# A change to a kernel

A Trainium2 kernel in Tile. Each change is traced through the code before it is run; then its result is given, and at the end why.

## The inputs

From the reference program:

~~~python
kernel_name = 'mk_adaln_d2_jaxref_r8_9d8ab7'
~~~

The reference program's inputs, by name, type and shape:

~~~text
L0_attn_x: float32 [8, 512, 128]
L0_attn_ln1_w: float32 [128]
L0_attn_ln1_b: float32 [128]
L0_attn_ln2_w: float32 [128]
L0_attn_ln2_b: float32 [128]
L0_attn_q_w: float32 [128, 128]
L0_attn_q_b: float32 [128]
L0_attn_k_w: float32 [128, 128]
L0_attn_k_b: float32 [128]
L0_attn_v_w: float32 [128, 128]
L0_attn_v_b: float32 [128]
L0_attn_o_w: float32 [128, 128]
L0_attn_o_b: float32 [128]
L0_attn_in_proj_w: float32 [128, 512]
L0_attn_conv_w: float32 [256, 4]
L0_attn_conv_b: float32 [256]
L0_attn_x_proj_w: float32 [256, 40]
L0_attn_dt_w: float32 [8, 256]
L0_attn_dt_b: float32 [256]
L0_attn_A_log: float32 [256, 16]
L0_attn_D_param: float32 [256]
L0_attn_ssm_out_w: float32 [256, 128]
L0_attn_mix_weight: float32 [128]
L0_attn_ffn_w1: float32 [128, 512]
L0_attn_ffn_b1: float32 [512]
L0_attn_ffn_w2: float32 [512, 128]
L0_attn_ffn_b2: float32 [128]
L0_ffn_Wr1: float32 [128, 32]
L0_ffn_br1: float32 [32]
L0_ffn_Wr2: float32 [32, 8]
L0_ffn_br2: float32 [8]
L0_ffn_Ws1: float32 [128, 512]
L0_ffn_bs1: float32 [512]
L0_ffn_Ws2: float32 [512, 128]
L0_ffn_bs2: float32 [128]
L0_ffn_We1: float32 [8, 128, 512]
L0_ffn_be1: float32 [8, 512]
L0_ffn_We2: float32 [8, 512, 128]
L0_ffn_be2: float32 [8, 128]
L0_c: float32 [8, 128]
L0_wmod: float32 [128, 768]
L1_attn_Wq: float32 [128, 128]
L1_attn_bq: float32 [128]
L1_attn_Wk: float32 [128, 128]
L1_attn_bk: float32 [128]
L1_attn_Wv: float32 [128, 128]
L1_attn_bv: float32 [128]
L1_ffn_W_r: float32 [128, 128]
L1_ffn_W_k: float32 [128, 128]
L1_ffn_W_v: float32 [128, 128]
L1_ffn_mu_r: float32 [128]
L1_ffn_mu_k: float32 [128]
L1_c: float32 [8, 128]
L1_wmod: float32 [128, 768]
~~~

## The kernel

This version passes the check below. Parts that the changes do not touch are left out, as marked.

~~~python
from contextlib import ExitStack
from itertools import chain
import concourse.bass as bass
import concourse.tile as tile
from concourse import mybir
from concourse._compat import with_exitstack
F32 = mybir.dt.float32
BF16 = mybir.dt.bfloat16
U32 = mybir.dt.uint32
AF = mybir.ActivationFunctionType
ALU = mybir.AluOpType
AX = mybir.AxisListType
PSUM = bass.MemoryType.PSUM
DRAM = bass.MemoryType.DRAM
P = 128
NB = 8
T = 512
NTT = T // P
C = 128
NH, HD = 16, 8
NG = NH // 4
HV = HD + 1
DI, DS, DC, DR = 256, 16, 4, 8
NDI = DI // P
NE = 8
# ... lines 26 to 28 left out
PADS = 65 - NB
NEG = -1.0e30
EPS = 1e-5
MIX, REST, SECOND = range(3)
_VEC = [
    ("ln1_w", 1), ("ln1_b", 1), ("ln2_w", 1), ("ln2_b", 1), ("q_b", NG), ("k_b", NG),
    ("o_b", 1), ("conv_w", NDI * DC), ("conv_b", NDI), ("dt_b", NDI), ("A_log", NDI * DS),
    ("D", NDI), ("mix", 1), ("ffn_b1", NFF), ("ffn_b2", 1), ("br1", 1),
    ("b1", (NE + 1) * NFF), ("b2", NE + 1), ("mu_r", 1), ("mu_k", 1),
]
_WA = [
    ("q", NG * P), ("k", NG * P), ("v", NH * HV), ("o", NG * C), ("in", 2 * DI),
    ("xp", NDI * 80), ("so", NDI * C), ("f1", FF), ("f2", NFF * C), ("r1", 32),
]
# ... lines 43 to 49 stand in the diff
    at, out = 0, {}
    for name, n in spec:
        out[name] = (at, at + n)
        at += n
    return out, at
VEC, NVEC = _cols(_VEC)
# ... lines 56 to 59 left out
MSK, NMSK = _cols(_MASK)
# ... lines 61 to 78 left out
):
    nc = tc.nc
    const = ctx.enter_context(tc.tile_pool(name="const", bufs=1))
    pmm = ctx.enter_context(tc.tile_pool(name="pmm", bufs=3, space=PSUM))
    dram = ctx.enter_context(tc.tile_pool(name="dram", bufs=2, space=DRAM))
    io = ctx.enter_context(tc.tile_pool(name="io", bufs=1))
    lnp = ctx.enter_context(tc.tile_pool(name="lnp", bufs=1))
# ... lines 86 to 93 left out
    wr2_sb = const.tile([32, NE], F32, name="wr2_sb")
# ... lines 95 to 97 left out
    def cv(name, j=0, n=1):
        a, _ = VEC[name]
        return vec_sb[:, a + j : a + j + n]
    def cw(name):
        a, b = WA[name]
        return wa_sb[:, a:b]
    def cc(name):
        a, b = CST[name]
        return cst_sb[:, a:b]
    def crow(name):
        a, b = ROW[name]
# ... lines 109 to 114 stand in the diff
    nc.vector.tensor_copy(ident_b, ident)
    masks_b = const.tile([P, NMSK], BF16, name="masks_b")
    mask_b, maskT_b = (masks_b[:, a:b] for a, b in (MSK["mask"], MSK["maskT"]))
    own = const.tile([P, 10 + NG + NDI * DS + NB], F32, name="own")
    qb_s = own[:, 10 : 10 + NG]
    A_sb = own[:, 10 + NG : 10 + NG + NDI * DS].rearrange("p (c n) -> p c n", c=NDI)
    alpha, beta, ob_a = (own[:, k : k + 1] for k in range(1, 4))
    omu = own[:, 4:6]
    mhalf = own[:, 6:10]
    nc.gpsimd.memset(mhalf, -0.5)
    xT = const.tile([P, NB, T], F32, name="xT")
    def mm_tile(name):
        return pmm.tile([P, 512], F32, tag="mm", name=name)
    mods = []
    with tc.tile_pool(name="modp", bufs=1) as modp:
# ... lines 130 to 132 left out
        for l in range(2):
            wm = modp.tile([P, 6, C], F32, name=f"wm{l}")
            nc.sync.dma_start(out=wm, in_=wmod[l].rearrange("p (j c) -> p j c", j=6))
            ct = modp.tile([P, NB], F32, name=f"ct{l}")
# ... lines 137 to 158 left out
    def mod(l, j, b):
        return mods[l][:, j, b : b + 1]
# ... lines 161 to 171 left out
    def weave(*parts):
        live = []
        for k, (pieces, whole, begin, end) in enumerate(parts):
            live.append([begin, k, iter(pieces), (end - begin) / whole])
        while live:
            part = min(live)
            cost = next(part[2], None)
            if cost is None:
                live.remove(part)
            else:
                part[0] += cost * part[3]
    marks = []
    def mark(ins):
        marks[:] = [ins.ins]
    def paced(pieces):
        pieces, cost = iter(pieces), 0.0
        while cost is not None:
            if marks:
                with tc.issue_after(marks[0]):
                    cost = next(pieces, None)
            else:
                cost = next(pieces, None)
            if cost is not None:
                yield cost
# ... lines 196 to 213 stand in the diff
        for j, (_, lo) in enumerate(blocks):
# ... lines 215 to 221 stand in the diff
        sd = lnp.tile([P, NTT], F32, tag=f"ln_r{lane}", name=f"{name}_r")
# ... lines 223 to 229 stand in the diff
                rps[:, k : lo + P],
                lhsT=sd[:, j : j + 1].to_broadcast([P, P]),
                rhs=ident[:, k - lo :],
                start=True,
                stop=True,
            )
# ... lines 236 to 243 stand in the diff
    NQ = NB // 2
    wb_sb = const.tile([P, NWB], F32, name="wb_sb")
    at2 = []
    def cwb(name):
        lo, hi = WB[name]
        return wb_sb[:, lo:hi]
    def half(k):
        return slice(U * k, U * k + U)
    def attention2(s, at):
        hT = at.tile([P, 2, T], F32, tag="pr", name=f"hT{s}", bufs=2)[:, 0, :]
        yield from layernorm(hT, xT[:, s, :], mod(1, 1, s), mod(1, 0, s), f"lnc{s}", SECOND)
        kv = at.tile([P, NB, 2, C], F32, tag="kv", name=f"kv{s}", bufs=1)
        q = at.tile([P, NQ, C], F32, tag="q2", name=f"q2_{s}", bufs=1)
        bias = crow("qkv_b").unsqueeze(1)
        for i0 in range(0, NB, 2):
            ps = mm_tile(f"kv{s}_{i0}")
            for i in range(2):
                for k in range(2):
                    nc.tensor.matmul(
                        ps[half(k), 2 * C * i : 2 * C * (i + 1)],
                        lhsT=hT[:, (i0 + i) * U : (i0 + i + 1) * U],
                        rhs=cwb("qkv")[:, C:],
                        start=True,
                        stop=True,
                    )
            nc.vector.tensor_add(
                kv[:, i0 : i0 + 2, :, :].rearrange("p i k c -> p i (k c)"),
                ps.rearrange("p (i c) -> p i c", i=2),
                bias[:, :, C:].to_broadcast([P, 2, 2 * C]),
            )
            yield 0.9
        ps = mm_tile(f"q2{s}")
        for i in range(NQ):
            for k in range(2):
                nc.tensor.matmul(
                    ps[half(k), C * i : C * (i + 1)],
                    lhsT=hT[:, (NQ * k + i) * U : (NQ * k + i + 1) * U],
                    rhs=cwb("qkv")[:, :C],
                    start=True,
                    stop=True,
                )
        nc.vector.tensor_add(
            q, ps.rearrange("p (i c) -> p i c", i=NQ), bias[:, :, :C].to_broadcast([P, NQ, C])
        )
        yield 0.9
        yield from paced(attended(s, at, q, kv))
    def attended(s, at, q, kv):
        sc = at.tile([P, NQ, NB, H1], F32, tag="sc", name=f"sc{s}", bufs=1)
        def summed(last):
            i, pr = last
# ... lines 294 to 300 left out
        for i in range(NQ):
            pr = at.tile([P, NB, C], F32, tag="pr", name=f"pr{s}_{i}", bufs=2)
# ... lines 303 to 310 left out
        scale = float(D1) ** -0.5
# ... lines 312 to 317 left out
        nc.scalar.activation(sc, sc, AF.Exp, scale=scale)
        nc.scalar.activation(mx, mx, AF.Exp, scale=-scale)
        sm = at.tile([P, NQ, H1], F32, tag="sm", name=f"sm{s}", bufs=1)
        nc.vector.tensor_reduce(sm, sc.rearrange("p i j h -> p i h j"), AX.X, ALU.add)
        nc.vector.scalar_tensor_tensor(
            sm, mx, float(PADS), sm, op0=ALU.mult, op1=ALU.add
# ... lines 324 to 326 left out
        ao = at.tile([P, NQ, C], F32, tag="ao", name=f"ao1_{s}", bufs=1)
        def gathered(last):
            i, pr = last
            nc.vector.tensor_reduce(ao[:, i, :], pr.rearrange("p j c -> p c j"), AX.X, ALU.add)
        last = None
        for i in range(NQ):
            pr = at.tile([P, NB, C], F32, tag="pr", name=f"pv{s}_{i}", bufs=2)
            s4 = [P, NB, H1, D1]
            nc.gpsimd.tensor_mul(
                pr.rearrange("p j (h d) -> p j h d", d=D1),
                kv[:, :, 1, :].rearrange("p j (h d) -> p j h d", d=D1),
                sc[:, i, :, :].unsqueeze(3).to_broadcast(s4),
            )
            if last:
                gathered(last)
# ... lines 342 to 347 stand in the diff
                out=kept[NQ * k : NQ * (k + 1)].rearrange("i u c -> u i c"), in_=ao[half(k)]
            )
        at2.append(kept)
    def load_x(b):
        xin = io.tile([P, NTT, C], F32, tag="xio", name=f"xin{b}")
        nc.sync.dma_start(out=xin, in_=x[b].rearrange("(j p) c -> p j c", p=P))
        ps = mm_tile(f"xT{b}")
        for j in range(NTT):
            nc.tensor.transpose(ps[:, j * P : (j + 1) * P], xin[:, j, :], ident)
        nc.scalar.copy(xT[:, b, :], ps)
    with ExitStack() as l0:
# ... lines 359 to 362 left out
        ssm = l0.enter_context(tc.tile_pool(name="ssm", bufs=2))
        wk = l0.enter_context(tc.tile_pool(name="wk", bufs=2))
        a2 = l0.enter_context(tc.tile_pool(name="a2", bufs=2))
        mpad = const.tile([P, NTT, 4, 32], F32, name="mpad")
        nc.gpsimd.memset(mpad, 0.0)
        def quadrant(i):
            return slice(32 * i, 32 * i + 32)
        def attention(b):
            h, xn = ready[b]
            va = act.tile([P, NTT, NH * HV + 32 - HV], F32, tag="va", name=f"va{b}", bufs=2)
            nc.gpsimd.memset(va[:, :, NH * HV :], 0.0)
            for j0 in range(0, NTT, 2):
                ps = mm_tile(f"v{b}_{j0}")
                for j in range(2):
                    nc.tensor.matmul(
                        ps[:, j * NH * HV : (j + 1) * NH * HV],
                        lhsT=xn[:, (j0 + j) * P : (j0 + j + 1) * P],
                        rhs=cw("v"),
# ... lines 381 to 383 left out
                nc.vector.tensor_add(
                    va[:, j0 : j0 + 2, : NH * HV],
                    ps[:, : 2 * NH * HV].rearrange("p (j c) -> p j c", j=2),
                    crow("v_b").unsqueeze(1).to_broadcast([P, 2, NH * HV]),
                )
                yield 0.6
            qTs, kTs, sums, avs = {}, {}, {}, {}
            def projections(g):
                ps = mm_tile(f"q{b}_{g}")
                nc.tensor.matmul(
                    ps, lhsT=cw("q")[:, g * P : (g + 1) * P], rhs=xn, start=True, stop=True
                )
                qT = act.tile([P, T], F32, tag="qT", name=f"qT{b}_{g}", bufs=2)
                nc.scalar.activation(qT, ps, AF.Identity, bias=qb_s[:, g : g + 1], scale=qscale)
                yield 0.9
                ps = mm_tile(f"k{b}_{g}")
                nc.tensor.matmul(
# ... lines 401 to 447 stand in the diff
                    nc.tensor.transpose(
                        ps[:, qi * P : (qi + 1) * P],
                        mpad[:, qi, :, :].rearrange("p i d -> p (i d)"),
                        ident,
                    )
                mark(nc.vector.tensor_add(qTs[g], qTs[g], ps))
# ... lines 454 to 486 stand in the diff
                a = sums.pop(g)
                dps = mm_tile(f"den{b}_{g}")
                for j in range(NTT):
                    nc.tensor.matmul(
                        dps[:, 4 * j : 4 * j + 4],
# ... lines 492 to 496 left out
                rd = wk.tile([P, NTT * 4], F32, tag="rd", name=f"rd{b}_{g}")
                nc.vector.reciprocal(rd, dps[:, : NTT * 4])
                yield 0.9
                rps = mm_tile(f"rb{b}_{g}")
                for j in range(NTT):
                    for i in range(4):
                        nc.tensor.matmul(
                            rps[quadrant(i), j * P : (j + 1) * P],
                            lhsT=rd[:, 4 * j + i : 4 * j + i + 1].to_broadcast([P, 32]),
                            rhs=ident,
                            start=True,
                            stop=True,
# ... lines 509 to 544 stand in the diff
            for c in range(NDI):
                ps = mm_tile(f"xs{b}_{c}")
                nc.tensor.matmul(
                    ps, lhsT=cw("in")[:, c * P : (c + 1) * P], rhs=xn, start=True, stop=True
                )
                t = act.tile([P, T], F32, tag=f"xc{c}", name=f"xc{b}_{c}")
                nc.vector.tensor_scalar(
                    t, ps, cv("conv_w", c * DC + DC - 1), cv("conv_b", c), ALU.mult, ALU.add
                )
                for j in range(1, DC):
                    nc.vector.scalar_tensor_tensor(
                        t[:, j:],
                        ps[:, : T - j],
                        cv("conv_w", c * DC + DC - 1 - j),
                        t[:, j:],
                        op0=ALU.mult,
                        op1=ALU.add,
                    )
                xc.append(t)
                yield 0.9
            for c in range(NDI):
                ps = mm_tile(f"z{b}_{c}")
# ... lines 567 to 580 left out
            for c in range(NDI):
                nc.tensor.matmul(
                    ps[:80, :],
                    lhsT=cw("xp")[:, c * 80 : (c + 1) * 80],
                    rhs=xc[c],
# ... lines 586 to 588 left out
            xd = wk.tile([80, T], F32, tag="xd", name=f"xd_sb{b}", bufs=1)
            nc.scalar.copy(xd, ps[:80, :])
# ... lines 591 to 595 left out
            for c in range(NDI):
                ps = mm_tile(f"dt{b}_{c}")
# ... lines 598 to 600 left out
                    rhs=xd[0:DR, :],
                    start=True,
                    stop=True,
                )
                e = wk.tile([P, T], F32, tag="th", name=f"dte{b}_{c}")
# ... lines 606 to 612 stand in the diff
                nc.vector.scalar_tensor_tensor(e, w, -1.0, e, op0=ALU.add, op1=ALU.subtract)
                nc.gpsimd.tensor_sub(u, u, e)
                dt.append(u)
                dtx.append(w)
                yield 0.9
            yield 0.9
            for c in range(NDI):
                nc.scalar.activation(dtx[c], dtx[c], AF.Ln)
                nc.gpsimd.tensor_add(dt[c], dt[c], dtx[c])
                nc.gpsimd.tensor_mul(dtx[c], dt[c], xc[c])
            inputs[b] = xc, zs, bc, dt, dtx
        def ssm_scan(b, h, xc, zs, bc, dt, dtx):
            NN = 2
            units = [(n0, c) for n0 in range(0, DS, NN) for c in range(NDI)]
            das, bcs, summed = {}, {}, []
            def decays(n0, c):
                da = ssm.tile([P, NN, T], F32, tag="da", name=f"da{b}_{n0}_{c}", bufs=4)
                for n in range(NN):
                    nc.scalar.activation(
                        da[:, n, :], dt[c], AF.Exp, scale=A_sb[:, c, n0 + n : n0 + n + 1]
                    )
                das[n0, c] = da
            def add(n0, c, hs):
# ... lines 636 to 645 left out
            for u, (n0, c) in enumerate(units):
                if c == 0:
                    bcs = [
                        ssm.tile([P, NN, T], F32, tag=f"bc{k}", name=f"bc{b}_{n0}_{k}")
# ... lines 650 to 657 left out
                da = das.pop((n0, c))
# ... lines 659 to 676 left out
            for c in range(NDI):
                nc.gpsimd.tensor_mul(xc[c], xc[c], zs[c])
                yield 0.5
            yield 0.5
            ps = mm_tile(f"so{b}")
            for c in range(NDI):
                nc.tensor.matmul(
                    ps,
                    lhsT=cw("so")[:, c * C : (c + 1) * C],
                    rhs=xc[c],
# ... lines 687 to 689 left out
            nc.vector.scalar_tensor_tensor(h, ps, beta, h, op0=ALU.mult, op1=ALU.add)
            yield 1.0
        def head(b):
            load_x(b)
            yield 0.5
            h = act.tile([P, T], F32, tag="h", name=f"h{b}", bufs=3)
            yield from layernorm(h, xT[:, b, :], mod(0, 1, b), mod(0, 0, b), f"lna{b}", MIX)
            xn = act.tile([P, T], F32, tag="xn", name=f"xn{b}", bufs=2)
            yield from layernorm(xn, h, cv("ln1_w"), cv("ln1_b"), f"ln1{b}", MIX)
# ... lines 699 to 705 stand in the diff
                nc.tensor.matmul(
                    ps, lhsT=cw("f1")[:, m * P : (m + 1) * P], rhs=h2, start=True, stop=True
                )
                t = wk.tile([P, T], F32, tag="hid", name=f"hid{b}_{m}", bufs=4)
                nc.scalar.activation(t, ps, AF.Gelu, bias=cv("ffn_b1", m))
                hid.append(t)
            yield 3.4
            ps = mm_tile(f"f2{b}")
            for m in range(NFF):
                nc.tensor.matmul(
                    ps,
                    lhsT=cw("f2")[:, m * C : (m + 1) * C],
                    rhs=hid[m],
                    start=(m == 0),
                    stop=(m == NFF - 1),
                )
            nc.vector.scalar_tensor_tensor(h, ps, cv("ffn_b2"), h, op0=ALU.add, op1=ALU.add)
            nc.vector.scalar_tensor_tensor(
                xT[:, b, :], h, mod(0, 2, b), xT[:, b, :], op0=ALU.mult, op1=ALU.add
# ... lines 725 to 731 stand in the diff
            nc.tensor.matmul(ps[:32, :], lhsT=cw("r1"), rhs=hm, start=True, stop=True)
            r1 = wk.tile([32, T], F32, tag="tr", name=f"r1_sb{b}", bufs=1)
            nc.scalar.activation(r1, ps[:32, :], AF.Relu, bias=cv("br1")[:32])
            yield 0.9
            ps = mm_tile(f"lg{b}")
            for j in range(NTT):
                nc.tensor.matmul(
                    ps[:, j * NE : (j + 1) * NE],
# ... lines 740 to 744 left out
            sh = [P, NTT, NE]
            def wide(t):
                return t.unsqueeze(2).to_broadcast(sh)
            def over(t):
                return t.unsqueeze(1).to_broadcast(sh)
            lg = wk.tile(sh, F32, tag="lg", name=f"lg_sb{b}", bufs=1)
            nc.vector.tensor_add(
                lg, ps[:, : NTT * NE].rearrange("p (j e) -> p j e", j=NTT), over(crow("br2"))
            )
            st = wk.tile([P, 6, NTT], F32, tag="rst", name=f"rst{b}")
# ... lines 755 to 793 left out
        def experts(b, hm, we):
            acc = wk.tile([P, T], F32, tag="moe", name=f"moe{b}", bufs=1)
            wd = None
            for e in range(NE + 1):
                we1 = wk.tile([P, FF], F32, tag="we1", name=f"we1{b}_{e}")
                nc.sync.dma_start(out=we1, in_=w1[:, e, :])
                we2 = wk.tile([P, NFF, C], F32, tag="we2", name=f"we2{b}_{e}")
# ... lines 801 to 826 left out
                if e:
                    nc.vector.scalar_tensor_tensor(
                        wb, ps, cv("b2", e), wb, op0=ALU.add, op1=ALU.mult
                    )
                    nc.gpsimd.tensor_add(acc, acc, wb)
                else:
                    nc.vector.tensor_scalar(acc, ps, cv("b2", 0), None, ALU.add)
                yield 3.4
            nc.vector.scalar_tensor_tensor(
                xT[:, b, :], acc, mod(0, 5, b), xT[:, b, :], op0=ALU.mult, op1=ALU.add
            )
        ready, inputs, routed = {}, {}, {}
        nc.sync.dma_start(out=wb_sb, in_=wb)
        def finish(b, h):
            yield from tail(b, h)
            yield from experts(b, *routed.pop(b))
        def some(pieces, n):
            for _ in range(n):
                cost = next(pieces, None)
                if cost is None:
                    break
# ... lines 848 to 862 stand in the diff
                    parts.append((attention2(b - 2, a2), 23.4, 0.0, 1.0))
# ... lines 864 to 872 stand in the diff
            pl1 = l0.enter_context(tc.tile_pool(name="pl1", bufs=5, space=PSUM))
# ... lines 874 to 884 stand in the diff
            def eights(i):
                return xT[:, i, :].rearrange("p (u s) -> p s u", s=NB)
            def rows(t):
# ... lines 888 to 898 stand in the diff
                nc.tensor.matmul(ps, lhsT=cwb("k"), rhs=t[1], start=True, stop=True)
                nc.vector.tensor_scalar(t[1], ps, 0.0, None, ALU.max)
                nc.scalar.activation(t[1], t[1], AF.Square)
                ps = l1_tile(f"cr{name}")[:, :n]
                nc.tensor.matmul(ps, lhsT=cwb("r"), rhs=t[0], start=True, stop=True)
                nc.scalar.activation(r, ps, AF.Tanh, scale=0.5)
                yield 1.8
                ps = l1_tile(f"cv{name}")[:, :n]
                nc.tensor.matmul(ps, lhsT=cwb("v"), rhs=t[1], start=True, stop=True)
                nc.vector.scalar_tensor_tensor(r, r, 1.0, ps, op0=ALU.add, op1=ALU.mult)
                yield 0.9
            def stored(name, r, n, o, outs):
                ps = l1_tile(f"oT{name}")
                for j in range(n):
                    nc.tensor.transpose(
                        ps[:, j * P : (j + 1) * P], r[:, j * P : (j + 1) * P], ident
                    )
# ... lines 916 to 930 stand in the diff
                    nc.tensor.transpose(ps[:, j * P : (j + 1) * P], ai[:, j, :], ident)
                nc.tensor.transpose(ps[:, N - U : N], ai[:U, LAST // 2, :], ident[:U, :U])
                nc.vector.scalar_tensor_tensor(
                    xa.rearrange("p (s u) -> p s u", u=U),
                    ps[:, :N].rearrange("p (s u) -> p s u", u=U),
                    mod(1, 2, i),
                    eights(i)[:, :LAST, :],
                    op0=ALU.mult,
                    op1=ALU.add,
                )
                yield 0.9
# ... lines 942 to 966 stand in the diff
                        if cost is None:
# ... lines 968 to 1002 stand in the diff
                nc.scalar.copy(past[:, :, 1, 1:], now[:, :, 0, : U - 1])
                yield 0.9
            def closed(k):
                four = slice(NQ * k, NQ * (k + 1))
# ... lines 1007 to 1037 stand in the diff
    out[..., :HD] = w.reshape(w.shape[:-1] + (NH, HD))
    return out.reshape(w.shape[:-1] + (NH * n,))
def _columns(v):
    return v.reshape(-1, P).T
def _rows(w):
    return w.reshape(-1, P, w.shape[-1]).transpose(1, 0, 2).reshape(P, -1)
def _constants():
    import numpy as np
    c = np.zeros((P, NCST), np.float32)
    def put(name, a):
        lo, hi = CST[name]
# ... lines 1049 to 1055 stand in the diff
def _masks():
    import numpy as np
    at = np.arange(P)
    m = np.where(at[None, :] > at[:, None], NEG, 0.0).astype(np.float32)
    return np.concatenate([m, m.T], axis=1)
def _laid_out(g):
    import numpy as np
    def cat(spec, parts):
        out = np.concatenate([parts[name] for name, _ in spec], axis=1)
        assert out.shape[1] == sum(n for _, n in spec)
        return np.ascontiguousarray(out)
    k_b = _pad_heads(g["L0_attn_k_b"]).reshape(NH, 32)
    k_b[:, HD] = 1.0
    v_b = _pad_heads(g["L0_attn_v_b"], HV).reshape(NH, HV)
    v_b[:, HD] = 1.0
    br1 = np.zeros((P, 1), np.float32)
    br1[:32, 0] = g["L0_ffn_br1"]
    xp = g["L0_attn_x_proj_w"]
    xpw = np.zeros((DI, 80), np.float32)
# ... lines 1075 to 1077 left out
    b1 = np.concatenate([g["L0_ffn_bs1"][None], g["L0_ffn_be1"]])
# ... lines 1079 to 1123 left out
def kernel(**inputs):
# ... lines 1125 to 1131 left out
    for name, a in laid.items():
        arrays[f"in_{name}_dram"] = a
        args.append(
            nc.dram_tensor(
# ... lines 1136 to 1138 left out
    args.append(nc.dram_tensor("out_0_dram", (NB, T, C), F32, kind="ExternalOutput").ap())
# ... lines 1140 to 1143 left out
~~~

## The check

Each version is built for the chip and then run in the instruction-level simulator with its race detector on. The run must end, and the outputs must be finite and agree with the reference within bounds. A version can fail by a data race, a semaphore race, a deadlock, NaN or inf, wrong values, a read of memory that it has not written, or a refusal by the build. The simulator fills memory that was never written with NaN and refuses most reads of bytes that still belong to an earlier tile. Tile gives a tile its slot at its first write; tiles of one tag take their slots in the order in which the code first writes them, while other ready work may be reordered; a deadlock over slots is found when the kernel is built. The race detector takes semaphore waits and drains, with what follows from them, as order. Queue order serves between TensorE's matmuls and transposes, except in the row-tile case below; on another engine it does not order a compute instruction's write after an earlier compute instruction's read, whatever the distance. It also counts as data races, when nothing orders them, two engines on one PSUM bank and 32-partition quadrant, reads included; two matmuls from different row tiles of one tiling mode into one bank and quadrant; and two Pool instructions in which different Q7 cores both read or both write the same 16 partitions, the cores being counted from each operand's start partition. A wait on an engine's compute instruction covers its earlier compute instructions. Most reads of SBUF or PSUM bytes last written under another tensor's name are refused, padding included.

## Change 1, to the kernel above

~~~diff
--- before.py
+++ after.py
@@ -43,7 +43,7 @@
 _WB = [("qkv", 3 * C), ("r", C), ("k", C), ("v", C)]
 _ROW = [("v_b", NH * HV), ("br2", NE), ("qkv_b", 3 * C)]
 _CONST = [
-    ("ident", P), ("mean", P), ("den", 4), ("iota", NE),
+    ("ident", P), ("centre", P), ("mean", 1), ("den", 4), ("iota", NE),
 ]
 _MASK = [("mask", P), ("maskT", P)]
 def _cols(spec):
@@ -109,6 +109,7 @@
         return row_sb[:, a:b]
     ident = cc("ident")
     mean_w = cc("mean")
+    centre = cc("centre")
     den_w = cc("den")
     iota8 = cc("iota")
     ident_b = const.tile([P, P], BF16, name="ident_b")
@@ -196,18 +197,15 @@
     def alone(*parts):
         for _ in chain(*parts):
             pass
-    def normalised(src, name, lane, cost=0.9, n=T, ring=mm_tile):
+    def normalised(src, name, lane, cost=0.9, n=T, ring=mm_tile, wait=0.0):
         mps = ring(f"{name}_m")[:, :n]
-        d = lnp.tile([P, T], F32, tag=f"ln_d{lane}", name=f"{name}_d")[:, :n]
-        if len(src.shape) == 3:
-            mps, d = (t.rearrange("p (a b) -> p a b", a=src.shape[1]) for t in (mps, d))
-        nc.tensor.matmul(mps, lhsT=mean_w, rhs=src, start=True, stop=True)
-        nc.vector.tensor_sub(d, src, mps)
-        if len(src.shape) == 3:
-            d = d.rearrange("p a b -> p (a b)")
+        to = mps if len(src.shape) == 2 else mps.rearrange("p (a b) -> p a b", a=src.shape[1])
+        nc.tensor.matmul(to, lhsT=centre, rhs=src, start=True, stop=True)
         yield cost
         sq = lnp.tile([P, T], F32, tag=f"ln_s{lane}", name=f"{name}_s")
-        nc.scalar.activation(sq[:, :n], d, AF.Square)
+        nc.scalar.activation(sq[:, :n], mps, AF.Square)
+        d = lnp.tile([P, T], F32, tag=f"ln_d{lane}", name=f"{name}_d")[:, :n]
+        nc.scalar.copy(d, mps)
         yield cost
         vps = ring(f"{name}_v")
         blocks = [(k, min(k, n - P)) for k in range(0, n, P)]
@@ -215,7 +213,7 @@
             nc.tensor.matmul(
                 vps[:, j : j + 1],
                 lhsT=sq[:, lo : lo + P],
-                rhs=mean_w[:, 0:1],
+                rhs=mean_w,
                 start=True,
                 stop=True,
             )
@@ -223,7 +221,7 @@
         nj = len(blocks)
         nc.vector.tensor_scalar(sd[:, :nj], vps[:, :nj], EPS, None, ALU.add)
         nc.gpsimd.tensor_tensor(sd[:, :nj], sd[:, :nj], mhalf[:, :nj], ALU.pow)
-        yield cost
+        yield cost + wait
         rps = ring(f"{name}_rb")
         for j, (k, lo) in enumerate(blocks):
             nc.tensor.matmul(
@@ -236,8 +234,8 @@
         nc.vector.tensor_mul(d, d, rps[:, :n])
         yield cost
         return d
-    def layernorm(dst, src, scale, bias, name, lane, cost=0.9, n=T, ring=mm_tile):
-        d = yield from normalised(src, name, lane, cost, n, ring)
+    def layernorm(dst, src, scale, bias, name, lane, cost=0.9, n=T, ring=mm_tile, wait=0.0):
+        d = yield from normalised(src, name, lane, cost, n, ring, wait)
         nc.scalar.activation(dst, d, AF.Identity, bias=bias, scale=scale)
         yield cost
     U = T // NB
@@ -342,6 +340,9 @@
             last = i, pr
             yield 1.6
         gathered(last)
+        if s == NB - 1:
+            at2.append(ao)
+            return
         kept = dram.tile([NB, U, C], F32, tag=f"ao{s}", name=f"kept{s}", bufs=1)
         for k in range(2):
             nc.sync.dma_start(
@@ -401,47 +402,52 @@
                     ps, lhsT=cw("k")[:, g * P : (g + 1) * P], rhs=xn, start=True, stop=True
                 )
                 kT = act.tile([P, T], F32, tag="kT", name=f"kT{b}_{g}", bufs=2)
-                mark(nc.vector.tensor_scalar(kT, ps, cv("k_b", g), None, ALU.add))
+                nc.scalar.activation(kT, ps, AF.Identity, bias=cv("k_b", g))
                 qTs[g], kTs[g] = qT, kT
                 yield 0.9
-            def products(name, n, d, mask, lhs, rhs):
+            def products(name, mask, parts):
                 tiles = [
                     psc.tile([P, 2, 512], F32, tag="sc", name=f"{name}_{pr}") for pr in range(2)
                 ]
-                for i in range(4):
-                    nc.tensor.matmul(
-                        tiles[i // 2][:, i % 2, :n],
-                        lhsT=lhs[quadrant(i)],
-                        rhs=rhs[quadrant(i)],
-                        start=True,
-                        stop=False,
-                    )
-                for i in range(4):
-                    nc.tensor.matmul(
-                        tiles[i // 2][:, i % 2, d : d + P],
-                        lhsT=ident_b,
-                        rhs=mask,
-                        start=False,
-                        stop=True,
-                    )
+                for c0, n, d, lhs, rhs in parts:
+                    for i in range(4):
+                        nc.tensor.matmul(
+                            tiles[i // 2][:, i % 2, c0 : c0 + n],
+                            lhsT=lhs[quadrant(i)],
+                            rhs=rhs[quadrant(i)],
+                            start=True,
+                            stop=False,
+                        )
+                    for i in range(4):
+                        nc.tensor.matmul(
+                            tiles[i // 2][:, i % 2, d : d + P],
+                            lhsT=ident_b,
+                            rhs=mask,
+                            start=False,
+                            stop=True,
+                        )
                 return tiles
-            def maxima(g, qi):
+            STEPS = ((0, 1), (2,), (3,))
+            def maxima(g, step):
                 qT, kT = qTs[g], kTs[g]
-                n = (qi + 1) * P
-                tiles = products(
-                    f"s{b}_{g}_{qi}", n, qi * P, mask_b, qT[:, qi * P : n], kT[:, :n]
-                )
-                for pr in range(2):
-                    mark(
-                        nc.vector.tensor_reduce(
-                            mpad[:, qi, 2 * pr : 2 * pr + 2, HD : HD + 1],
-                            tiles[pr][:, :, :n],
-                            AX.X,
-                            ALU.max,
-                            negate=True,
+                parts, c0 = [], 0
+                for qi in STEPS[step]:
+                    n = (qi + 1) * P
+                    parts.append((c0, n, c0 + qi * P, qT[:, qi * P : n], kT[:, :n]))
+                    c0 += n
+                tiles = products(f"s{b}_{g}_{step}", mask_b, parts)
+                for qi, (a, n, _, _, _) in zip(STEPS[step], parts):
+                    for pr in range(2):
+                        mark(
+                            nc.vector.tensor_reduce(
+                                mpad[:, qi, 2 * pr : 2 * pr + 2, HD : HD + 1],
+                                tiles[pr][:, :, a : a + n],
+                                AX.X,
+                                ALU.max,
+                                negate=True,
+                            )
                         )
-                    )
-                yield 0.6 + 0.25 * (qi + 1)
+                yield 0.6 + 0.25 * c0 / P
             def shifts(g):
                 ps = mm_tile(f"mT{b}_{g}")
                 for qi in range(NTT):
@@ -454,33 +460,39 @@
                 avs[g] = pacc.tile([P, T], F32, tag="acc", name=f"av{b}_{g}")
                 yield 1.2
             exs = {}
-            def exponentials(g, kj):
+            def exponentials(g, step):
                 qT, kT = qTs[g], kTs[g]
-                n = T - kj * P
-                tiles = products(
-                    f"e{b}_{g}_{kj}", n, 0, maskT_b, kT[:, kj * P : (kj + 1) * P], qT[:, kj * P :]
-                )
+                parts, c0 = [], 0
+                for qi in reversed(STEPS[len(STEPS) - 1 - step]):
+                    kj = NTT - 1 - qi
+                    n = T - kj * P
+                    parts.append((c0, n, c0, kT[:, kj * P : (kj + 1) * P], qT[:, kj * P :]))
+                    c0 += n
+                tiles = products(f"e{b}_{g}_{step}", maskT_b, parts)
                 ex = []
                 for pr in range(2):
-                    t = wk.tile([P, 2, T], F32, tag="ex", name=f"ex{b}_{g}_{kj}_{pr}")
-                    nc.scalar.activation(t[:, :, :n], tiles[pr][:, :, :n], AF.Exp)
+                    t = wk.tile([P, 2, T], F32, tag="ex", name=f"ex{b}_{g}_{step}_{pr}")
+                    nc.scalar.activation(t[:, :, :c0], tiles[pr][:, :, :c0], AF.Exp)
                     ex.append(t)
-                exs[g, kj] = ex
-                yield 0.6 + 0.25 * (NTT - kj)
-            def values(g, kj):
-                ex = exs.pop((g, kj))
-                n = T - kj * P
-                for i in range(4):
-                    c0 = (4 * g + i) * HV
-                    nc.tensor.matmul(
-                        avs[g][quadrant(i), kj * P :],
-                        lhsT=va[:, kj, c0 : c0 + 32],
-                        rhs=ex[i // 2][:, i % 2, :n],
-                        start=(kj == 0),
-                        stop=(kj == NTT - 1),
-                    )
-                if kj == NTT - 1:
-                    a = act.tile([P, T], F32, tag="at", name=f"at{b}_{g}", bufs=2)
+                exs[g, step] = ex
+                yield 0.6 + 0.25 * c0 / P
+            def values(g, step):
+                ex, c0 = exs.pop((g, step)), 0
+                for qi in reversed(STEPS[len(STEPS) - 1 - step]):
+                    kj = NTT - 1 - qi
+                    n = T - kj * P
+                    for i in range(4):
+                        at = (4 * g + i) * HV
+                        nc.tensor.matmul(
+                            avs[g][quadrant(i), kj * P :],
+                            lhsT=va[:, kj, at : at + 32],
+                            rhs=ex[i // 2][:, i % 2, c0 : c0 + n],
+                            start=(kj == 0),
+                            stop=(kj == NTT - 1),
+                        )
+                    c0 += n
+                if step == len(STEPS) - 1:
+                    a = act.tile([P, T], F32, tag="at", name=f"at{b}_{g}", bufs=3)
                     nc.scalar.copy(a, avs.pop(g))
                     sums[g] = a
             def projected(g):
@@ -509,36 +521,44 @@
                         )
                 mark(nc.vector.tensor_mul(a, a, rps))
                 yield 0.9
+                sums[g] = a
+                if g % 2 == 0:
+                    return
                 ps = mm_tile(f"ao{b}_{g}")
-                nc.tensor.matmul(
-                    ps, lhsT=cw("o")[:, g * C : (g + 1) * C], rhs=a, start=True, stop=True
-                )
-                if g == 0:
+                for k in (g - 1, g):
+                    nc.tensor.matmul(
+                        ps,
+                        lhsT=cw("o")[:, k * C : (k + 1) * C],
+                        rhs=sums.pop(k),
+                        start=(k == g - 1),
+                        stop=(k == g),
+                    )
+                if g == 1:
                     ao = wk.tile([P, T], F32, tag="th", name=f"ao_sb{b}")
                     nc.scalar.activation(ao, ps, AF.Identity, bias=ob_a, scale=alpha)
                     nc.gpsimd.tensor_add(h, h, ao)
                 else:
                     nc.vector.scalar_tensor_tensor(h, ps, alpha, h, op0=ALU.mult, op1=ALU.add)
-                yield 0.9
+                yield 1.8
             yield from projections(0)
-            for qi in range(NTT):
-                yield from maxima(0, qi)
+            for k in range(len(STEPS)):
+                yield from maxima(0, k)
             for g in range(NG):
                 yield from shifts(g)
                 others = chain(
                     projections(g + 1) if g + 1 < NG else (), projected(g - 1) if g else ()
                 )
-                for k in range(NTT):
+                for k in range(len(STEPS)):
                     yield from exponentials(g, k)
                     next(others, None)
                     if g + 1 < NG and k:
                         alone(maxima(g + 1, k - 1))
                     values(g, k)
-                    yield 0.6 + 0.25 * k
+                    yield 0.85 + 0.25 * k
                     next(others, None)
+                if g + 1 < NG:
+                    yield from maxima(g + 1, len(STEPS) - 1)
                 alone(others)
-                if g + 1 < NG:
-                    yield from maxima(g + 1, NTT - 1)
             yield from projected(NG - 1)
         def ssm_inputs(b, xn):
             xc, zs = [], []
@@ -606,7 +626,7 @@
                 nc.scalar.activation(e, ps, AF.Abs, bias=cv("dt_b", c))
                 nc.scalar.activation(e, e, AF.Exp, scale=-1.0)
                 u = act.tile([P, T], F32, tag=f"dt{c}", name=f"dtu{b}_{c}")
-                nc.vector.tensor_scalar(u, ps, cv("dt_b", c), 0.0, ALU.add, ALU.max)
+                nc.scalar.activation(u, ps, AF.Relu, bias=cv("dt_b", c))
                 w = act.tile([P, T], F32, tag=f"dtx{c}", name=f"dtw{b}_{c}")
                 nc.gpsimd.tensor_scalar(w, e, 1.0, 1.0, ALU.add, ALU.mult)
                 yield 0.9
@@ -699,7 +719,7 @@
             ready[b] = (h, xn)
         def tail(b, h):
             h2 = wk.tile([P, T], F32, tag="tr", name=f"h2{b}", bufs=1)
-            yield from layernorm(h2, h, cv("ln2_w"), cv("ln2_b"), f"ln2{b}", REST, 1.4)
+            yield from layernorm(h2, h, cv("ln2_w"), cv("ln2_b"), f"ln2{b}", REST, 1.4, wait=1.6)
             hid = []
             for m in range(NFF):
                 ps = mm_tile(f"f1{b}_{m}")
@@ -725,7 +745,9 @@
             )
             yield 3.4
             hm = act.tile([P, T], F32, tag="hm", name=f"hm{b}")
-            yield from layernorm(hm, xT[:, b, :], mod(0, 4, b), mod(0, 3, b), f"lnb{b}", REST, 1.4)
+            yield from layernorm(
+                hm, xT[:, b, :], mod(0, 4, b), mod(0, 3, b), f"lnb{b}", REST, 1.4, wait=1.6
+            )
             yield from routing(b, hm)
         def routing(b, hm):
             ps = mm_tile(f"r1{b}")
@@ -848,15 +870,15 @@
                 yield cost
         def after(b):
             yield from ssm_inputs(b, ready[b][1])
-        BEGUN = 8
+        BEGUN = 7
         ahead = attention(0)
         alone(head(0), after(0), some(ahead, BEGUN))
         with tc.manual_schedule(engines={mybir.EngineType.PE, mybir.EngineType.Activation, mybir.EngineType.DVE}):
             behind = None
             for b in range(NB):
                 h = ready[b][0]
-                parts = [(ahead, 47.5, 0.0, 1.0)]
-                parts.append((paced(ssm_scan(b, h, *inputs.pop(b))), 19.3, 0.0, 0.83))
+                parts = [(ahead, 42.7, 0.0, 1.0)]
+                parts.append((paced(ssm_scan(b, h, *inputs.pop(b))), 19.3, 0.0, 0.88))
                 if b + 1 < NB:
                     parts.append((head(b + 1), 9.5, 0.1, 0.55))
                 if b >= 2:
@@ -864,9 +886,9 @@
                 if b + 1 < NB:
                     parts.append((after(b + 1), 8.0, 0.8, 0.97))
                     ahead = attention(b + 1)
-                    parts.append((some(ahead, BEGUN), 7.9, 0.85, 1.0))
+                    parts.append((some(ahead, BEGUN), 7.3, 0.85, 1.0))
                 if behind:
-                    parts.append((behind, 88.3, 0.0, 1.0))
+                    parts.append((behind, 91.5, 0.0, 1.0))
                 weave(*parts)
                 behind = finish(b, h)
             banks.close()
@@ -874,11 +896,19 @@
             def l1_tile(name):
                 return pl1.tile([P, 512], F32, tag="mm", name=name)
             LAST = NB - 1
-            def kept2(name, tag, pool, bufs):
+            def halves_of(pool, tag, name, bufs):
                 t = pool.tile([P, 2, T], F32, tag=tag, name=name, bufs=bufs)
+                return t[:, 0, :], t[:, 1, :]
+            def kept2(name):
+                t = wk.tile([P, 2, T], F32, tag="ex", name=name)
                 return t.rearrange("p k t -> p (k t)").rearrange("p (i k u) -> p i k u", k=2, u=U)
-            now, past = kept2("now", "ex", wk, 2), kept2("past", "ex", wk, 2)
-            x2 = kept2("x2", "da", ssm, 4)
+            now, past = kept2("now"), kept2("past")
+            x7, x0 = (
+                act.tile([P, T], F32, tag=f"xc{k}", name=f"xz{k}").rearrange(
+                    "p (i u) -> p i u", u=U
+                )
+                for k in range(2)
+            )
             nc.vector.memset(past[:, :, 1, 0:1], 0.0)
             gate = own[:, 10 + NG + NDI * DS :]
             nc.vector.tensor_scalar(gate, mods[1][:, 5, :], 0.5, None, ALU.mult)
@@ -888,11 +918,12 @@
                 return t.rearrange("(u s) c -> u s c", s=NB)
             def mixed_channels(name, n, cur, prev, t, r):
                 for k, mu in enumerate(("mu_r", "mu_k")):
-                    nc.gpsimd.tensor_scalar(
-                        t[k], prev, omu[:, k : k + 1], 0.0, ALU.mult, ALU.add
-                    )
+                    tk = t[k] if len(cur.shape) == 2 else t[k].rearrange(
+                        "p (a b) -> p a b", a=cur.shape[1]
+                    )
+                    nc.scalar.activation(tk, prev, AF.Identity, scale=omu[:, k : k + 1])
                     nc.vector.scalar_tensor_tensor(
-                        t[k], cur, cv(mu), t[k], op0=ALU.mult, op1=ALU.add
+                        tk, cur, cv(mu), tk, op0=ALU.mult, op1=ALU.add
                     )
                 yield 0.9
                 ps = l1_tile(f"ck{name}")[:, :n]
@@ -916,15 +947,20 @@
                 nc.scalar.copy(o[:, :n, :], ps[:, : n * P].rearrange("p (j c) -> p j c", c=C))
                 for k in range(2):
                     nc.sync.dma_start(out=outs[k], in_=o[half(k), :n, :])
+            def late(tag, name):
+                return act.tile([P, T], F32, tag=tag, name=name)
+            def fetched(i0):
+                two = halves_of(ssm, "bc0", f"ai{i0}", 2)
+                for i, ai in zip((i0, i0 + 1), two):
+                    ai = ai.rearrange("p (j c) -> p j c", c=C)
+                    for s in range(LAST):
+                        nc.sync.dma_start(out=ai[half(s % 2), s // 2, :], in_=at2[s][i])
+                    fetch[i] = ai
+            fetch = {}
             def mixing(i, lane):
                 N = LAST * U
                 M = N - U
-                ai, o = (
-                    t.rearrange("p (j c) -> p j c", c=C)
-                    for t in halves_of(ssm, "bc0", f"ai{i}", 2)
-                )
-                for s in range(LAST):
-                    nc.sync.dma_start(out=ai[half(s % 2), s // 2, :], in_=at2[s][i])
+                ai = fetch.pop(i)
                 xa, hp = (t[:, :N] for t in halves_of(ssm, "da", f"xa{i}", 4))
                 ps = l1_tile(f"aoT{i}")
                 for j in range(LAST // 2):
@@ -942,25 +978,27 @@
                 yield from layernorm(
                     hp, xa, mod(1, 4, i), mod(1, 3, i), f"lnd{i}", lane, 0.9, N, l1_tile
                 )
-                nc.scalar.copy(x2[:, i, 1, :], xa[:, :U])
+                nc.scalar.copy(x0[:, i, :], xa[:, :U])
                 nc.scalar.copy(now[:, i, 1, :], hp[:, :U])
                 nc.scalar.copy(past[:, i, 0, :], hp[:, N - U :])
                 t = [v[:, :M] for v in halves_of(ssm, "hs", f"mix{i}", 3)]
-                r = ssm.tile([P, 2, T], F32, tag="bc1", name=f"rg{i}")[:, 0, :M]
+                r = late(f"zs{i % 2}", f"rg{i}")[:, :M]
                 yield from mixed_channels(i, M, hp[:, U:], hp[:, :M], t, r)
                 nc.vector.scalar_tensor_tensor(
                     r, r, gate[:, i : i + 1], xa[:, U:], op0=ALU.mult, op1=ALU.add
                 )
                 yield 0.9
+                o = late(f"dt{i % 2}", f"xout{i}").rearrange("p (j c) -> p j c", c=C)
                 stored(
                     i, r, M // P, o, [rows(out[i])[:, 1 + k : LAST : 2, :] for k in range(2)]
                 )
                 yield 0.9
-            def halves_of(pool, tag, name, bufs):
-                t = pool.tile([P, 2, T], F32, tag=tag, name=name, bufs=bufs)
-                return t[:, 0, :], t[:, 1, :]
             def pair(i, lanes):
-                both = [mixing(i, lanes[0]), mixing(i + 1, lanes[1])]
+                both = [mixing(i + k, lanes[k]) for k in range(2)]
+                for k in range(2):
+                    yield next(both[k])
+                if i + 2 < NB:
+                    fetched(i + 2)
                 while both:
                     for m in both[:]:
                         cost = next(m, None)
@@ -968,35 +1006,35 @@
                             both.remove(m)
                         else:
                             yield cost
+            def through(sp):
+                yield from attention2(sp, a2)
+                fetched(0)
             SHARE = 4
             weave(
-                (behind, 88.3, 0.0, 1.0),
+                (behind, 91.5, 0.0, 1.0),
                 (
-                    chain(
-                        attention2(LAST - 1, a2),
-                        *(pair(i, (MIX, SECOND)) for i in range(0, SHARE, 2)),
-                    ),
-                    23.4 + 11 * SHARE, 0.0, 1.0,
+                    chain(through(LAST - 1), *(pair(i, (MIX, SECOND)) for i in range(0, SHARE, 2))),
+                    23.4 + 11.7 * SHARE, 0.0, 1.0,
                 ),
             )
             def wide(j):
                 return mods[1][:, j, :].unsqueeze(2).to_broadcast([P, NB, U])
             def closing():
-                ai = ssm.tile([P, 2, T], F32, tag="bc0", name="ai_z")[:, 0, :]
-                ai = ai.rearrange("p (j c) -> p j c", c=C)
-                nc.sync.dma_start(
-                    out=ai, in_=at2[LAST].rearrange("(j i) u c -> (i u) j c", i=2)
-                )
                 ps = l1_tile("aoT_z")
                 for j in range(NQ):
-                    nc.tensor.transpose(ps[:, j * P : (j + 1) * P], ai[:, j, :], ident)
-                xz = x2[:, :, 0, :]
-                nc.vector.tensor_mul(xz, ps.rearrange("p (i u) -> p i u", u=U), wide(2))
+                    nc.tensor.transpose(ps[:, j * P : (j + 1) * P], at2[LAST][:, j, :], ident)
+                def queries(t):
+                    return t.rearrange("p (k j) u -> p j k u", k=2)
+                nc.vector.tensor_mul(
+                    queries(x7), ps.rearrange("p (j k u) -> p j k u", k=2, u=U), queries(wide(2))
+                )
                 nc.vector.tensor_add(
-                    xz, xz, xT.rearrange("p i (u s) -> p i u s", s=NB)[:, :, :, LAST]
-                )
-                yield 0.9
-                d = yield from normalised(xz, "lnz", SECOND, 0.9, T, l1_tile)
+                    x7, x7, xT.rearrange("p i (u s) -> p i u s", s=NB)[:, :, :, LAST]
+                )
+                yield 0.9
+                d = yield from normalised(
+                    x7.rearrange("p i u -> p (i u)"), "lnz", SECOND, 0.9, T, l1_tile
+                )
                 d = d.rearrange("p (i u) -> p i u", u=U)
                 nc.vector.tensor_mul(d, d, wide(4))
                 nc.vector.tensor_add(now[:, :, 0, :], d, wide(3))
@@ -1007,31 +1045,34 @@
                 def flat(t):
                     return t[:, four].rearrange("p i k u -> p (i k u)")
                 t = halves_of(ssm, "hs", f"mix_z{k}", 3)
-                r, o = halves_of(ssm, "bc1", f"rg_z{k}", 2)
+                r = late(f"zs{k}", f"rg_z{k}")
                 yield from mixed_channels(f"_z{k}", T, flat(now), flat(past), t, r)
                 r3 = r.rearrange("p (i c) -> p i c", i=NQ)
                 nc.vector.tensor_mul(
                     r3, r3, gate[:, four].unsqueeze(2).to_broadcast([P, NQ, 2 * U])
                 )
-                nc.vector.tensor_add(r, r, flat(x2))
-                yield 0.9
+                for j, x in enumerate((x7, x0)):
+                    r2 = r3[:, :, j * U : (j + 1) * U]
+                    nc.vector.tensor_add(r2, r2, x[:, four])
+                yield 0.9
+                o = late(f"dt{k}", f"xout_z{k}").rearrange("p (j c) -> p j c", c=C)
                 stored(
-                    f"_z{k}", r, NQ, o.rearrange("p (j c) -> p j c", c=C),
+                    f"_z{k}", r, NQ, o,
                     [
                         out[four].rearrange("i (u s) c -> u s i c", s=NB)[:, s]
                         for s in (LAST, 0)
                     ],
                 )
                 yield 0.9
-        weave(
-            (attention2(LAST, a2), 23.4, 0.0, 1.0),
-            (
-                chain(*(pair(i, (MIX, REST)) for i in range(SHARE, NB, 2))),
-                11 * (NB - SHARE), 0.0, 1.0,
-            ),
-        )
-        alone(closing())
-        weave((closed(0), 4.5, 0.0, 1.0), (closed(1), 4.5, 0.0, 1.0))
+            weave(
+                (attention2(LAST, a2), 23.4, 0.0, 1.0),
+                *(
+                    (pair(i, (MIX, REST)), 23.4, 0.15 + 0.45 * k, 0.7 + 0.45 * k)
+                    for k, i in enumerate(range(SHARE, NB, 2))
+                ),
+            )
+            alone(closing())
+            weave((closed(0), 4.5, 0.0, 1.0), (closed(1), 4.5, 0.0, 1.0))
 def _pad_heads(w, n=32):
     import numpy as np
     out = np.zeros(w.shape[:-1] + (NH, n), w.dtype)
@@ -1049,7 +1090,8 @@
         c[: a.shape[0], lo:hi] = a
     at = np.arange(P)
     put("ident", np.eye(P))
-    put("mean", np.full((P, P), 1.0 / P))
+    put("centre", np.eye(P) - 1.0 / P)
+    put("mean", np.full((P, 1), 1.0 / P))
     put("den", at[:, None] == 32 * np.arange(4)[None, :] + HD)
     put("iota", np.tile(np.arange(NE), (P, 1)))
     return c
~~~

### Trace

1. Hunks in order.
 - `_CONST`: "mean" shrinks from P columns to 1; "centre" (P) is added.
 - `normalised`: one matmul with `centre`, Square and copy on ScalarE from PSUM; `wait` only changes a pace cost.
 - `attended`: for s == 7, `ao` (SBUF, tag "ao", pool a2) is kept in `at2` with no DRAM store.
 - `products`/`maxima`/`exponentials`/`values`: four steps become three, and two blocks share a bank.
 - `projected`: two groups accumulate into one PSUM tile; tag "at" gets bufs=3.
 - dt: Relu on ScalarE.
 - `BEGUN` and weights change.
 - Second layer: x7/x0 in tags xc0/xc1, `r` in zs0/zs1, `o` in dt0/dt1, `fetched` with tag bc0, `pair` reordered, and the tail moved under the manual schedule.
 - `_constants`: centre = I − 1/P, mean [P,1].

2. Constants. `centre` is symmetric, so lhsT.T @ src = src − mean. `put("mean", np.full((P,1),1/P))` fits one column, and the `rhs=mean_w` output is vps[:, j:j+1]. NCST comes from `_cols`, presumably, and the host uses the same CST. The 3-D src case is `to` rearranged [P,a,b]; no caller passes it now, since x7 is flattened. mps is read flat. This closes.

3. `normalised` PSUM: Square and copy are both on ScalarE and both read mps, so there is no two-engine collision. `d` in ln_d is first written after sq; each tag has its own slot, bufs=1 per lane. The old d of the lane is last read by the activation into dst or, for "lnz", by the additions. Layernorms of one lane run sequentially within a lane: MIX by head and pair lane 0, SECOND by attention2, by pair lane 1 in the first two pairs and by `closing`, REST by tail and by pair lane 1 in the last two pairs. In the last weave, attention2(7) uses SECOND, while pair(4) and pair(6) both use (MIX, REST).

4. Do pair(4) and pair(6) overlap? Begins and ends are 0.15–0.7 and 0.6–1.15, with 23.4 declared. Suspicion: interleaving in one lane with bufs=1 gives a deadlock? Pair 6's tile ln_d0 would be first written after pair 4's was; pair 4's later reads come after in program order. In the normalised generator, d is written and then read two yields later. If pair 6 writes ln_d0 before pair 4's last read is traced, the slot needs a release that depends on an instruction later in order, which is a cycle on an in-order engine. The layernorm is early in each pair: pair 4 has costs aoT 0.9, layernorm 6×0.9 per member, then mixed. One mixing costs 0.9 + layernorm (0.9×6: matmul, sq, the left-out vps lines' yield perhaps, sd, rps, activation) + 0.9+1.8+0.9+0.9+0.9. Sum 0.9+5.4+5.4=11.7, which agrees with `11.7 * SHARE`. Two members make 23.4. The pace is 0.55/23.4 per unit. Pair 4's layernorms end when each member has passed 6.3, both 12.6, so at 0.15+0.296=0.446. Pair 6 starts at 0.6. The lanes do not overlap.

5. Other tags shared by pairs 4 and 6. "da" bufs 4: pair 4 takes two, pair 6 takes two. "hs" bufs 3: mix4, mix5, then mix6 and mix7; mix6's first write takes the third, and mix7 needs mix4's release. Pair 6's mixed_channels start after 6.3 each, at 0.6+0.296=0.896; pair 4 ends at 0.7. "zs0": rg4 is written at about 0.45 and released by its stored; rg6 comes after 0.89. "dt0": same. "bc0" bufs=2: fetched(i0) takes one tile with two halves. `halves_of` allocates one tile per call.

6. fetched(4) is called inside pair(2) after its first yields; ai2 is consumed by the transposes before the first yield. Bufs 2: tile ai0, ai2, ai4, ai6. fetched(6) occurs in pair(4) after both members' first next; `fetch.pop(i)` runs when mixing starts, with fetched(0) in `through` before pair(0). Is fetch[4] set before pair(4)? pair(2) ran fetched(4) since 4 < NB. The members pop at the first next, before fetched(i+2). The order is sound.

7. `at2[s][i]` for s in range(LAST): at2 indices need to be appended in order. attention2(6) runs in `through` before `fetched(0)`, so at2 has 0..6. Tags ao{s} are DRAM, one per s. fetched loads all of s = 0..6 into partition halves s%2, columns s//2: column 3 has only half(0) for s=6, and the transpose reads `ai[:U, LAST // 2, :]`. No unwritten bytes are read. kept[i] is [U, C], and the destination is [64,128]. Good.

8. at2[7] = ao, pool a2, tag "ao", bufs=1. attention2(7) is the last user; is a2 still open in `closing`? Added indentation: the last weaves now sit under `with tc.manual_schedule`, inside l0 as before, so a2 lives. The closing read is `at2[LAST][:, j, :]`, with ao [P, NQ, C], U=64 and partition = k*64+u for half k, query NQ*k+j. The transpose gives ps[c, j*128 + k*64+u], the view (j k u) matches, and queries(x7) maps (k j) u to [p,j,k,u], with image i = 4k+j. Before, kept[NQ*k+j]; same. `queries(wide(2))`: wide returns [P,NB,U] already three-dimensional, broadcast, while `queries` rearranges "p (k j) u"; x7 is [P,8,64] as well. Splitting dim 1 of the broadcast is stride-wise legal. Does operand rank 4 (p + 3 free) fit? x7 out is j,k,u: 3 free dims; fine.

9. x7 is wk/act tag xc0 with the default name "act" pool; act is in the left-out lines. The xc tags are used by ssm_inputs(7) and ssm_scan(7), all traced before x7's first write. Relu, dt: PSUM read by ScalarE only, better than before. x0 in xc1 is written per i by mixing (`x0[:, i, :]`), columns i=0..7 all by `closing`/`closed`. x0's first write comes before x7's; separate tags. x7 fully written by `queries`. past/now: past[:, :, 1, 0] memset, past[:,:,1,1:] copied, past[:, i, 0, :] by mixing; fine. Does `ex` (bufs 2) hold now and past while anything else uses ex? Attention has ended by then. Does `behind` (finish 7) use xc, zs, dt or ex? finish uses h2, hid, hm, tr, moe; "hm" is its own tag. Fine.

10. late tags: zs{i%2} and dt{i%2} in act. Were zs tiles of that shape, in act, one per c? The original lines are left out (`zs` at 567–580). If they were in another pool, the new tags merely add 2 KB each. Pair(i) members i, i+1 use parities 0 and 1. In `closed(0)` and `closed(1)`: zs0/zs1, dt0/dt1; distinct. hs bufs=3: mix_z0, mix_z1. `t` for closed(k) comes from halves_of as a tuple; t[k] rank: cur=flat(now), "p (i k u)" of now[:, four] (contiguous), rank 2. For mixing cur = hp[:, U:], rank 2. Good. Columns: closed half k has i, then (k=0: LAST-row x7, k=1: x0); r2 = r3[:, :, j*U:], x7 for j=0, matching now[...,0,:]. r3 has 2U=128 per i. Right.

11. products packing. Step 0: qi=0 n=128 c0=0; qi=1 n=256 c0=128; total 384. Per bank (tiles [P,2,512] is two banks): group A matmul start=True into cols 0:128 clears the bank's bits; then the mask matmul for A with start=False, bits set there, accumulates. Then part B start=True clears bits of the bank, and writes cols 128:384; the mask at 128+128=256:384 accumulates. Part A is already complete, its data kept. Correct. Row tiles: the i-th lhs quadrant i (K=32) goes to bank i: different banks for four row tiles, tiles[i//2][:, i%2]. Mask matmul is K=128 full. Then part B's quadrant matmul i to bank i follows the mask full-array matmul of bank i. Part A quadrant i and part B quadrant i share the row tile. No two row tiles of one mode meet in one bank.

12. exponentials: step 0 → STEPS[2]=(3,), kj=0, n=512; step 1 → (2,), kj=1, n=384; step 2 → reversed (1,0): kj=2 n=256 c0=0, kj=3 n=128 c0=256. mask at d=c0. The diagonal block is first in each part; right. values: kj=0 start, kj=3 stop, columns kj*P:. ex slice c0:c0+n, width 512−kj·128. Good. In `values` the inner name `at` is local. maxima: negate max over a:a+n, n including masked cells of each qi. mpad fully refreshed.

13. Order of shifts and maxima: maxima(g+1, k−1) for k=1,2 gives 0,1, then step 2 after. projections(g+1) has two yields; next(others) at k=0 runs q, next the k projection before k=1's maxima? others next twice in k=0 iteration: q piece, then kT piece (sets qTs on its second next). At k=1 maxima reads qTs[g+1]. Set. exs tag "ex" bufs 2: two tiles each step; the tiles of step k are read by values(k) before step k+1. Good.
 Is `others` complete in the remaining? For g + 1 < NG projected(g−1) follows after: pieces at k=1 and 2. The mark on kT is removed; marks holds the last instruction only for pacing.

14. "at" bufs=3: sums[g] kept until odd g. Live: at0, at1; values(2) writes at2 at the end of g=2, while projected(1) was drained by alone(others) only after values(2). Live at0, at1, at2: three. projected(1) pops 0 and 1. For g=3: at3 needs at0's slot, released. Then `a = sums.pop(g)` and `sums[g]=a` restore. PSUM accumulation over k is a contiguous group with start and stop. ob_a added once, at g==1; wk "th". Within `attention`, h is first read there. Across b, at0 of b+1 follows. Is "th" bufs 2 shared with dt's e and ao_sb? Same as the former use pattern, each written and read within a piece or two: e is written, then read after one yield; ao_sb is within one piece; a cycle needs three live, and e tiles at most one live at a time.

15. ScalarE mixing: `nc.scalar.activation(tk, prev, AF.Identity, scale=omu[...])` has a per-partition scale and no bias; legal as for decays. omu is written in left-out lines. In 13 BEGUN=7: attention(0) pieces: v 2, proj 2, maxima 3 = 7, so it stops before shifts, mirroring the former 8 (2+2+4). Costs 1.2+1.8+3×0.6+0.25×(3+3+4)=7.3, matching. mpad of b+1 is written by that advance while ahead(b) may still be at work: begin 0.85; attention b's last mpad read is shifts(3), earlier than `projected(3)`.

16. mpad clash: b's shifts(3) is traced at roughly 42.7 − (shift 1.2+ steps ~7 + projected 3.6) ≈ 0.7; b+1's maxima begin after v and projections, after 0.85. Program order holds. The psc ring in bank order likewise; pmm holds one tile per piece, but normalised rings of 3: mps is held for a yield (Square and copy one piece later), as d formerly freed it sooner. Holders between yields: normalised mps is now held from its matmul to the copy after one yield, in up to three lanes at once (MIX head, REST behind, SECOND attention2), with pmm bufs=3.

17. Is that a deadlock? It needs a fourth mm tile whose slot is one of three still-held, with its release unable to come first, for example because it is traced later on an in-order engine. Before, vps (read across the possible left-out yield), rps similarly were held over yields: the lines between `vps` matmuls and `sd` and between rps and the multiply are left out. Held mps needs three lanes at the same point plus other users; slots rotate by release, not position, if allocated from free ones. Head spans 0.1–0.55 and its two layernorms, tail's two layernorms, attention2's one: coincidence of all three between the same pieces is required. SECOND's layernorm starts at 0 of each attention2 and costs 0–5.4 of 23.4, so 0–0.23; MIX's starts at 0.1+0.05·0.5; REST's ln2 starts at 0 with costs 1.4 over 91.5, ending at about 0.11. SECOND's mps hold is at about 0–0.04; REST's at 0–0.015; MIX's first after 0.12. Three at once does not occur for mps. REST's lnb mps is at about 0.17. At most two held leaves one slot.

18. l1_tile ring has 5, four holders at most among pairs plus mm tiles of attention2. The SBUF total cannot be formed from the print; "at" adds 2 KB, bc1 use drops, NCST grows by 1 column. `banks.close()` frees PSUM before pl1: 3+5=8 banks fits.

19. Weighing: nothing certain fails. Riskiest is the shared bank in `products`, closed by each part's start and stop finishing before the next start, then the direct SBUF read of ao, closed by a2 being open within l0. A pass is forecast, with remaining doubt on SBUF space and slot order.

Verdict before the run: it passes the check (chance of passing: 77 in 100).

### Result

The version deadlocked.

~~~text
DeadlockException: Deadlock detected!
Tile we10_2_1943 (needed by I-1944, InstDMACopy from kernel.py::821) is waiting for a slot of tag 'we1' of pool 'wk' (bufs=2); all of that tag's slots are held by we10_0_1713, we10_1_1836.
Tile we20_2_1945 (needed by I-1946, InstDMACopy from kernel.py::823) is waiting for a slot of tag 'we2' of pool 'wk' (bufs=2); all of that tag's slots are held by we20_0_1715, we20_1_1838.
Tile va2_2409 (needed by I-2410, InstMemset from kernel.py::374) is waiting for a slot of tag 'va' of pool 'act' (bufs=2); all of that tag's slots are held by va0_294, va1_1145.
Tile xin3_2763 (needed by I-2764, InstDMACopy from kernel.py::354) is waiting for a slot of tag 'xio' of pool 'io' (bufs=1); all of that tag's slots are held by xin2_1425.
Tile xc1_0_1083 (needed by I-1084, InstTensorScalarPtr from kernel.py::571) is waiting for a slot of tag 'xc0' of pool 'act' (bufs=1); all of that tag's slots are held by xc0_0_236.
Tile so0_1127 (needed by I-1128, InstMatmult from kernel.py::703) is waiting for a slot of tag 'mm' of pool 'pmm' (bufs=3); all of that tag's slots are held by rb0_2_1088, xs1_0_1081, xs1_1_1120.
If the tiles on a line above must be live at the same time, raise bufs= for their tag or give some of them another tag.
  line 1182, in kernel: with tile.TileContext(nc) as tc:
~~~

## Trying a fix

In the message, `so0` waits for an `mm` slot; `rb0_2`, `xs1_0` and `xs1_1` hold all three. `xc1_0` waits for `xc0_0`, bufs=1, whose last readers are the `so0` matmuls. DVE keeps its written order, so it stops at the write of `xc1_0`, the first reader of `xs1_0`, and never frees the other two. `after(b + 1)` begins at 0.8: xs_0 is traced there and xs_1 at 0.8 + 0.9 × 0.17 / 8 = 0.819. With the declared 19.3 as the scan's whole cost, `so` comes at 0.88 × 18.3 / 19.3 = 0.834. With 0.83 it came at 0.787, before both. The change to 0.88 set it off. A repair must trace `so` before the next block's first `xc` write. Restoring 0.83 does so and leaves the start of `after`, unchanged by the change, where it was.

~~~diff
--- before.py
+++ after.py
@@ -879,5 +879,5 @@
                 h = ready[b][0]
                 parts = [(ahead, 42.7, 0.0, 1.0)]
-                parts.append((paced(ssm_scan(b, h, *inputs.pop(b))), 19.3, 0.0, 0.88))
+                parts.append((paced(ssm_scan(b, h, *inputs.pop(b))), 19.3, 0.0, 0.83))
                 if b + 1 < NB:
                     parts.append((head(b + 1), 9.5, 0.1, 0.55))
~~~

The `so` matmuls are then traced at about 0.787, ahead of 0.8, in every iteration, so `xc0_0` can be released before DVE reaches `xc1_0`. No tile, byte or bank is added. The margin of 0.013 is narrow but rests on the same scan and start as in the passing version. The remaining doubt is a later fault that the build never reached: PSUM slots held by the new `normalised`, or slots in the second layer's reused tags. Chance of passing: 77 in 100.

The patched version passed the check.

The run confirms that the deadlock is gone and shows no second fault behind it; the patched version was not run on a chip. The patch cures the fault: the scan's last matmuls are traced before the next `xc` write. It gives up only the wider spread of the scan, and the rest of the change stays. A later begin for `after(b + 1)` was another place, untested. The try says that a repair must trace `so` before the next block's first `xc` write; that is too strict. A second slot for the `xc` tags would also let DVE pass that write, if SBUF has room; this was not tried. The 0.013 margin rests on the declared weights.

## Why change 1 failed

The deciding rule comes from the check's text: a tile gets its slot at its first write, and tiles of one tag are first written in code order. With one slot, the old image's last read must not need anything that a hand-fixed DVE order gives only at or after that write. The `so` matmuls, traced after it, needed an `mm` slot, and the readers of all three held slots stood at or behind that write on DVE. Tracing the last read before the write rules this out. Before the change the scan's end at 0.83 did so, by a small margin.

On a chip. The build stops while the instructions are being ordered, so no program exists and nothing reaches a chip.

The trace in hindsight. Step 1 reduced this hunk to "`BEGUN` and weights change", and no step worked out the new end of 0.88. Step 9 looked at the `xc` tags only for image 7, where no `after` follows. Step 16 tested the b to b+1 overlap for `mpad`, with the psc ring passed likewise, and not for the `xc` tags. Step 17 counted `mm` holders among layernorms only and omitted `after(b + 1)`, whose convolution tile is tied to a one-slot `xc` tag. Its conclusion that one slot is always left is therefore false: the message shows all three held.

The printed lines were nearly enough: the begin of `after(b + 1)`, the closing `yield 1.0` of `ssm_scan` and the weights give the order once the declared 19.3 is taken as the scan's whole cost. The tag `xc{c}` takes no `bufs=` in its call, and step 4's kind of calculation was never applied here.

Step 14 is also wrong in saying that `projected(1)` drains only after `values(2)`. By the printed yields, its `sums.pop(k)` runs at the `next(others, None)` just before the last `values(2, k)`. The three slots suffice either way.

Steps 4 and 17 also misread `normalised`: the lines around `sd` and `rps` stand in the diff and hold no further yield. `layernorm` therefore yields five times, not six, so one `mixing` costs 0.9 + 4.5 + 5.4 = 10.8 by its yields, and the agreement with 11.7 in step 4 is false. Its finding that the layernorms of pairs 4 and 6 do not overlap still stands.

To carry over. When a change moves the begin or end of a woven part, compute where the old image's last read of each single-slot tag is traced and where the next image's first write falls, under an engine order that is fixed by hand. If the read comes later, check whether it waits, through PSUM slots too, for anything behind that write.
